# A change to a kernel

A Trainium2 kernel in raw Bass. Each change is traced through the code before it is run; then its result is given, and at the end why.

## The inputs

The reference program's inputs, by name, type and shape:

~~~text
L0_attn_x: float32 [8, 1024, 256]
L0_attn_Wq: float32 [256, 256]
L0_attn_Wk: float32 [256, 256]
L0_attn_Wv: float32 [256, 256]
L0_attn_Wo: float32 [256, 256]
L0_attn_Wa: float32 [256, 16]
L0_attn_ba: float32 [16]
L0_attn_Wb: float32 [256, 16]
L0_attn_bb: float32 [16]
L0_attn_Wgd: float32 [256, 128]
L0_attn_Wgu: float32 [128, 256]
L0_attn_rms_w: float32 [16, 16]
L0_attn_qcw: float32 [256, 4]
L0_attn_qcb: float32 [256]
L0_attn_kcw: float32 [256, 4]
L0_attn_kcb: float32 [256]
L0_attn_vcw: float32 [256, 4]
L0_attn_vcb: float32 [256]
L0_ffn_gate_w: float32 [256, 8]
L0_ffn_w1: float32 [8, 256, 512]
L0_ffn_b1: float32 [8, 512]
L0_ffn_ln1_g: float32 [8, 512]
L0_ffn_ln1_b: float32 [8, 512]
L0_ffn_w2: float32 [8, 512, 256]
L0_ffn_b2: float32 [8, 256]
L0_ffn_ln_g: float32 [256]
L0_ffn_ln_b: float32 [256]
~~~

## The kernel

This version passes the check below. Parts that the changes do not touch are left out, as marked.

~~~python
from contextlib import ExitStack
import concourse.bass as bass
from concourse import mybir
F32 = mybir.dt.float32
F16 = mybir.dt.float16
I32 = mybir.dt.int32
ALU = mybir.AluOpType
ACT = mybir.ActivationFunctionType
AX = mybir.AxisListType.X
P = 128
B, T, D = 8, 1024, 256
H, DH = 16, 16
E, HID = 8, 512
TB = 128
NB = T // TB
KC = D // P
MC = HID // P
TAPS = 4
HALO = TAPS - 1
GRP = 3 * KC
HB = B // 2
HT = HB * TB
SUB = HT // P
XS = 4
UNITS = 2 * E
GT = 8
NG = TB // GT
STEP = 9
LN_EPS = 1e-5
RMS_EPS = 1e-6
NORM_MIN = 1e-12
HEAD_STEPS = 3 * 2 + 2 + 3 * 3 + 6
GATE_STEPS = 10
GROUP_STEPS = GT * STEP + 5
BLOCK_STEPS = 2 + 3 * 3
MAGIC = float(0x5F3759DF)
def bass_delta_moe(nc, x, wqkv, cw, wab, wgd, wgu, wo, gate, w1, w2, b2, rows, cols, out):
    ctx = ExitStack()
    with ctx:
        def sb(name, shape, dt=F32):
            return ctx.enter_context(nc.sbuf_tensor(name, shape, dt))
        def ps(name, shape):
            return ctx.enter_context(nc.psum_tensor(name, shape, F32))
        def sem(name):
            return ctx.enter_context(nc.semaphore(name))
        qkv_dram = nc.dram_tensor("qkv_scratch", (2, 3, B, H * DH, TB), F32, kind="Internal").ap()
        ab_dram = nc.dram_tensor("ab_scratch", (2, 2, B, H, TB), F32, kind="Internal").ap()
        o_dram = nc.dram_tensor("o_scratch", (2, B, H * DH, TB), F32, kind="Internal").ap()
        ecol_dram = nc.dram_tensor("ecol_scratch", (E, P, 3 * MC), F32, kind="Internal").ap()
        w1_dram = nc.dram_tensor("w1_scratch", (E, P, 2 * KC * HID), F16, kind="Internal").ap()
# ... lines 51 to 53 left out
        minus_half = sb("minus_half", [P, P])
        CONSTS = (1.5, -1.0)
# ... lines 56 to 66 left out
        rows_sb = sb("rows_sb", [P, 2, D])
        NCOL = cols.shape[1]
# ... lines 69 to 72 left out
        ECOL = 3 * MC
# ... lines 74 to 78 left out
        junk = sb("junk", [P, D])
        stat = sb("stat", [P, XS, 6])
        acc = sb("acc", [P, 2, B, D])
# ... lines 82 to 98 left out
        head_tmp = sb("head_tmp", [P, DH, TB])
# ... lines 100 to 119 left out
        ecol_sb = sb("ecol_sb", [P, 2, 3, MC])
        share = sb("share", [P, 4, HB])
        hid = sb("hid", [P, 3, MC, HT])
        RAW = 2
        sq = sb("sq", [P, MC, HT])
        var_sb = sb("var_sb", [P, SUB])
        rstd = sb("rstd", [P, SUB])
        rstd_b = sb("rstd_b", [P, HT])
        y_sb = sb("y_sb", [P, SUB, D])
        oT = head_tmp
        oT_v = oT[:, :, :].rearrange("p (g b) t -> p g b t", g=KC)
        s_sb = sb("s_sb", [P, D])
        x_res = sb("x_res", [P, 2, D])
        fstat = sb("fstat", [P, 6])
        sq_flat = sq[:, :, :].rearrange("p m t -> p (m t)")
        gate_o = sq[:, 0:KC, :]
        gd_sb = sq[:, KC, :]
        z = sq_flat[:, 3 * HT:3 * HT + D]
        z2 = sq_flat[:, 3 * HT + D:3 * HT + 2 * D]
        stage = y_sb[:, :, :].rearrange("p c d -> p (c d)").rearrange("p (s t) -> p s t", s=2)
        ab_stage = hid[0:2 * H, 0, 0:2, :]
        xT32 = hid[:, 1, 0, :].rearrange("p (s k t) -> p s k t", s=2, k=KC)
        res = sb("res", [P, 2, D])
        pool_spare = sb("pool_spare", [P, 1])
        h_ps = ps("h_ps", [P, MC, HT])
        y_ps = ps("y_ps", [P, SUB, D])
        r_ps = ps("r_ps", [P, HT])
        m_ps = ps("m_ps", [P, HT])
# ... lines 148 to 163 left out
        HAND = 2
        FIRST = 1
        AHEAD = 2 * MC + 1
        N_CONST = 8 + len(CONSTS)
        N_IN = 13
        M_PREP, M_EXP, M_FIN = 2 * B + 2 * GRP + 2, 2, 2 * (3 + HB)
        def m_prep(tau):
            return 0 if isinstance(tau, int) and tau == 0 else tau * (M_PREP + M_EXP) + (tau - 1) * M_FIN
        def m_exp(tau):
            return (tau + 1) * M_PREP + tau * (M_EXP + M_FIN)
        def m_fin(tau):
            n_prep = NB if isinstance(tau, int) and tau == NB - 1 else tau + 2
            n_exp = NB if isinstance(tau, int) and tau == NB - 1 else tau + 2
            return n_prep * M_PREP + (tau + 1) * M_EXP + tau * M_FIN
        Y = 2 + UNITS
# ... lines 179 to 189 left out
        def schedule(eng, prep, experts, final):
            prep(0, 0)
            experts(0, 0)
            prep(1, 1)
            with eng.Fori(0, (NB - 2) // 2) as m:
                for j in range(2):
                    tau = m * 2 + (j + 1)
                    final(tau - 1, j % 2)
                    experts(tau, (j + 1) % 2)
                    prep(tau + 1, j % 2)
            final(NB - 2, 0)
            experts(NB - 1, 1)
            final(NB - 1, 1)
        def pipelined(first, turn, last):
            def of(eng):
                first()
                turn(0, 0)
                with eng.Fori(0, E // 2 - 1) as ep:
                    for j in range(1, 5):
                        turn(ep, j)
                for j in range(1, 4):
                    turn(E // 2 - 1, j)
                last()
            return of
        def tile_of(dram, tau, b):
            return dram[bass.ds(b, 1), bass.ds(tau * TB, TB), :].rearrange("o t d -> (o t) d")
        @block.sync
        def _(sp):
            sp.sem_inc(s["xn_ready"], XS)
            sp.sem_inc(s["res_done"], HAND)
            for t_ in ("y_full", "rb_sb", "step", "z_silu", "fsq"):
                sp.sem_inc(s[t_], FIRST)
            for o_ in out_s:
                sp.sem_inc(o_, 16 * FIRST)
            for t_ in ("h_done", "a_done"):
                sp.sem_inc(s[t_], AHEAD)
            sp.dma_start(cols_sb[:, :], cols).then_inc(s["w_in"], 16)
            sp.dma_start(rows_sb[:, :, :], rows.rearrange("(o r) d -> o r d", o=1).broadcast_to([P, 2, D])).then_inc(s["w_in"], 16)
            sp.dma_start(taps_b, cw.rearrange("(o k) c -> o k c", o=1).broadcast_to([P, TAPS, 3 * D])).then_inc(s["w_in"], 16)
            sp.dma_start(wqkv_raw, wqkv.rearrange("(k p) c -> p k c", p=P)).then_inc(s["w_in"], 16)
# ... lines 230 to 247 left out
            def prep(tau, par):
# ... lines 249 to 253 left out
                for g in range(GRP):
                    for half in range(2):
                        sp.wait_ge(s["m_free"], m_prep(tau) + 2 * B + g * 2 + half + 1)
                        dst = qkv_dram[par, g // KC, half * HB:(half + 1) * HB, (g % KC) * P:(g % KC + 1) * P, :]
                        sp.dma_start(dst.rearrange("b c t -> c b t"),
                                     stage[:, half, :].rearrange("p (b t) -> p b t", b=HB)).then_inc(qkv_out_s[half], 16)
                for half in range(2):
                    sp.wait_ge(s["m_free"], m_prep(tau) + 2 * B + 2 * GRP + half + 1)
                    for which in range(2):
                        dst = ab_dram[par, which, half * HB:(half + 1) * HB, :, :]
                        sp.dma_start(dst.rearrange("b h t -> h b t"),
                                     ab_stage[which * H:(which + 1) * H, half, :].rearrange("p (b t) -> p b t", b=HB)).then_inc(s["ab_out"], 16)
                for half in range(2):
                    sp.wait_ge(qkv_out_s[half], (tau + 1) * GRP * 16)
                sp.wait_ge(s["ab_out"], (tau + 1) * 4 * 16)
                if not (isinstance(tau, int) and tau < 2):
                    sp.wait_ge(s["o_ready"], tau - 1)
                if not (isinstance(tau, int) and tau < 1):
                    sp.wait_ge(s["head_step"], tau * HEAD_STEPS)
                for src, dst in ((1, kq[:, par, 0, :, :]), (0, kq[:, par, 1, :, :]), (2, bv[:, par, :, :])):
                    sp.dma_start(dst.rearrange("p d t -> p (d t)"),
                                 qkv_dram[par, src].rearrange("b (h d) t -> (b h) (d t)", h=H)).then_inc(s["heads_in"], 16)
                for which, dst in ((0, decay[:, par, :]), (1, beta[:, :])):
                    sp.dma_start(dst, ab_dram[par, which].rearrange("b h t -> (b h) t")).then_inc(s["heads_in"], 16)
            def experts(tau, par):
                with sp.Fori(0, E // 2) as ep:
                    for slot in range(2):
                        e = ep * 2 + slot
                        before = (tau * UNITS + ep * 4 + (slot * 2 - 2)) * MC
                        sp.wait_ge(s["h_done"], before + AHEAD)
                        sp.dma_start(w1_sb[:, slot, :, :, :].rearrange("p h k c -> p (h k c)"),
                                     w1_dram[bass.ds(e, 1)].rearrange("o p c -> (o p) c")).then_inc(w1_e_s[slot], 16)
                        sp.wait_ge(s["a_done"], before + AHEAD)
                        sp.dma_start(ecol_sb[:, slot, :, :].rearrange("p n m -> p (n m)"),
                                     ecol_dram[bass.ds(e, 1)].rearrange("o p c -> (o p) c")).then_inc(w1_e_s[slot], 16)
                        sp.wait_ge(s["y_full"], FIRST + tau * Y + ep * 4 + slot * 2)
                        sp.dma_start(w2_sb[:, slot, :, :],
                                     w2[bass.ds(e, 1)].rearrange("o (m p) d -> p (o m) d", p=P)).then_inc(w2_e_s[slot], 16)
            def final(tau, par):
                blocks_in = NB if isinstance(tau, int) and tau == NB - 1 else tau + 2
                sp.wait_ge(s["o_ready"], tau + 1)
                sp.dma_start(o_dram[par].rearrange("b (h j) t -> (b h) (j t)", h=H),
                             kq[:, par, 1, :, :].rearrange("p j t -> p (j t)")).then_inc(s["o_out"], 16)
                sp.wait_ge(s["o_out"], (tau + 1) * 16)
                sp.wait_ge(s["head_step"], blocks_in * HEAD_STEPS - (HEAD_STEPS - 3 * 2))
                for g in range(KC):
                    sp.dma_start(oT_v[:, g, :, :],
                                 o_dram[par].rearrange("b (g c) t -> g c b t", g=KC)[g]).then_inc(s["oT_in"], 16)
                with sp.Fori(0, B // 2) as bp:
                    for slot in range(2):
                        b = bp * 2 + slot
                        sp.wait_ge(s["res_done"], tau * B + b + 1)
                        sp.dma_start(x_res[:, slot, :], tile_of(x, tau, b)).then_inc(x_res_s[slot], 16)
                    for slot in range(2):
                        b = bp * 2 + slot
                        sp.wait_ge(s["res_done"], tau * B + b + HAND + 1)
                        sp.dma_start(tile_of(out, tau, b), res[:, slot, :]).then_inc(out_s[slot], 16)
            schedule(sp, prep, experts, final)
            for q in range(2):
                sp.wait_ge(out_s[q], (FIRST + NB * (B // 2)) * 16)
        @block.tensor
        def _(pe):
            def split3(out_, w_hi, w_lo, x_hi, x_lo, n, of):
                parts = ((w_hi, x_hi), (w_hi, x_lo), (w_lo, x_hi))
                for i, (a_, b_) in enumerate(parts):
                    last = nc.tensor.matmul(out_, a_, b_, start=(n == 0 and i == 0), stop=(n == of - 1 and i == 2))
                return last
            pe.wait_ge(s["const_ready"], N_CONST)
            pe.wait_ge(s["w_in"], N_IN * 16)
            nc.tensor.matmul(r_ps[:, 0:E * MC].rearrange("p (e m) -> p e m", m=MC), over_hid[:, :], b1_col, start=True, stop=True).then_inc(s["b1_ps"], 1)
            pe.wait_ge(s["setup_done"], 1)
            pe.wait_ge(s["b1_ready"], 1)
            def prep(tau, par):
                slots_ = (m_ps, r_ps)
                for bp in range(B // 2):
                    for slot in range(2):
                        i = m_prep(tau) + bp * 4 + slot
                        pe.wait_ge(s["xn_ready"], tau * B + bp * 2 + slot + XS + 1)
                        pe.wait_ge(s["m_free"], i - (1 if bp else slot))
                        for k in range(KC):
                            last = nc.tensor.transpose(slots_[slot][:, k * P:(k + 1) * P],
                                                       acc[:, par, bp * 2 + slot, k * P:(k + 1) * P], ident[:, :])
                        last.then_inc(s["m_full"], 1)
                    for slot in range(2):
                        pe.wait_ge(s["m_free"], m_prep(tau) + bp * 4 + slot + 1)
                        for k in range(KC):
                            last = nc.tensor.matmul(slots_[slot][:, 0:E], xT32[:, slot, k, :], gate_sb[:, k, :],
# ... lines 341 to 344 left out
                for g in range(GRP):
                    for half in range(2):
                        pe.wait_ge(s["m_free"], m_prep(tau) + 2 * B + g * 2 + half - 1)
                        o_ = slots_[half][:, :].rearrange("p (b t) -> p b t", b=HB)
                        for n in range(KC * TAPS):
# ... lines 350 to 355 left out
                for half in range(2):
                    pe.wait_ge(s["m_free"], m_prep(tau) + 2 * B + 2 * GRP + half - 1)
                    o_ = slots_[half][0:2 * H, :].rearrange("p (b t) -> p b t", b=HB)
                    for k in range(KC):
# ... lines 360 to 363 left out
            def experts(tau, par):
                pe.wait_ge(s["comb_ready"], tau + 1)
                for q in range(2):
                    i = m_exp(tau) + q
                    pe.wait_ge(s["m_free"], i)
                    nc.tensor.transpose(m_ps[:, 0:P], comb[:, par, q * HB:(q + 1) * HB, :].rearrange("p b c -> p (b c)"),
                                        ident[:, :]).then_inc(s["m_full"], 1)
                    pe.wait_ge(s["m_free"], i + 1)
                    pe.wait_ge(s["y_free"], tau * Y + q)
                    for b in range(HB):
                        if b > 0:
                            pe.wait_ge(s["b2_part"], (tau * 2 + q) * (HB - 1) + b)
                        nc.tensor.matmul(y_ps[:, b, :], combT[32 * b:32 * b + E, q, :], b2_sb[32 * b:32 * b + E, :],
                                         start=True, stop=True).then_inc(s["b2_part" if b < HB - 1 else "y_full"], 1)
                def h(ep, j, chunks):
                    slot, half = j // 2 % 2, j % 2
                    if half == 0 and 0 in chunks:
                        pe.wait_ge(w1_e_s[slot], (tau * (E // 2) + ep + j // 4 + 1) * 32)
                    if 0 in chunks:
                        pe.wait_ge(s["sq_done"], (tau * UNITS + ep * 4 + j) * MC)
                    rows_ = slice(half * HB, (half + 1) * HB)
                    for m in chunks:
                        for k in range(KC):
                            last = split3(h_ps[:, m, :].rearrange("p (b t) -> p b t", b=HB),
                                          w1_sb[:, slot, 0, k, m * P:(m + 1) * P], w1_sb[:, slot, 1, k, m * P:(m + 1) * P],
                                          xT_hi[:, par, k, rows_, HALO:], xT_lo[:, par, k, rows_, HALO:], k, KC)
                        last.then_inc(s["h_done"], 1)
                def turn(ep, j):
                    u = tau * UNITS + ep * 4 + j
                    pe.wait_ge(s["sq_sum"], u + 1)
                    pe.wait_ge(s["rb_sb"], FIRST + u)
                    for c in range(SUB):
                        last = nc.tensor.matmul(r_ps[:, c:c + 1], sq[:, 0, c * P:(c + 1) * P], over_hid[:, 0:1],
                                                start=True, stop=True)
                    last.then_inc(s["v_ps"], 1)
                    more = not (isinstance(ep, int) and ep * 4 + j == UNITS - 1)
                    if more:
                        h(ep, j + 1, range(0, MC // 2))
                    pe.wait_ge(s["v_rstd"], u + 1)
                    for c in range(SUB):
                        last = nc.tensor.matmul(r_ps[:, c * P:(c + 1) * P], rstd[:, c:c + 1].broadcast_to([P, P]), ident[:, :],
                                                start=True, stop=True)
                    last.then_inc(s["rb_ps"], 1)
                    if more:
                        h(ep, j + 1, range(MC // 2, MC))
                    if not (isinstance(ep, int) and ep * 4 + j == 0):
                        y(ep, j - 1)
                def y(ep, j):
                    slot, hs = j // 2 % 2, j % 2
                    if hs == 0:
                        pe.wait_ge(w2_e_s[slot], (tau * (E // 2) + ep + j // 4 + 1) * 16)
                    pe.wait_ge(s["a_done"], AHEAD + (tau * UNITS + ep * 4 + j + 1) * MC)
                    pe.wait_ge(s["y_free"], tau * Y + 2 + ep * 4 + j)
                    for c in range(SUB):
                        for m in range(MC):
                            last = nc.tensor.matmul(y_ps[:, c, :], hid[:, hs, m, c * P:(c + 1) * P], w2_sb[:, slot, m, :],
                                                    start=m == 0, stop=m == MC - 1)
                    last.then_inc(s["y_full"], 1)
                pipelined(lambda: h(0, 0, range(MC)), turn, lambda: y(E // 2 - 1, 3))(pe)
            def final(tau, par):
                for half in range(2):
                    i = m_fin(tau) + half * (3 + HB)
                    rows_ = slice(half * HB, (half + 1) * HB)
                    pe.wait_ge(s["m_free"], i)
                    for k in range(KC):
                        last = split3(m_ps[:, :].rearrange("p (b t) -> p b t", b=HB), wgd_hi[:, k, :], wgd_lo[:, k, :],
                                      xT_hi[:, par, k, rows_, HALO:], xT_lo[:, par, k, rows_, HALO:], k, KC)
                    last.then_inc(s["m_full"], 1)
                    for g in range(KC):
                        pe.wait_ge(s["m_free"], i + 1 + g)
                        nc.tensor.matmul(m_ps[:, :], wgu_sb[:, g * P:(g + 1) * P], gd_sb,
                                         start=True, stop=True).then_inc(s["m_full"], 1)
                    pe.wait_ge(s["og_done"], tau * 2 + half + 1)
                    for b in range(HB):
                        pe.wait_ge(s["m_free"], i + 3 + b)
                        for g in range(KC):
                            last = nc.tensor.matmul(m_ps[:, 0:D], gate_o[:, g, b * P:(b + 1) * P], wo_sb[:, g, :],
                                                    start=g == 0, stop=g == KC - 1)
                        last.then_inc(s["m_full"], 1)
            schedule(pe, prep, experts, final)
        @block.scalar
        def _(act):
            A = nc.scalar.activation
# ... lines 447 to 449 left out
            def prep(tau, par):
                def stats(b):
                    slot, n = b % XS, tau * B + b
                    act.wait_ge(x_in_s[slot], (tau * (B // XS) + b // XS + 1) * 16)
                    act.wait_ge(s["xstat"], n)
                    A(junk[:, :], x_in[:, slot, :], ACT.Identity, accum_out=stat[:, slot, 0:1]).then_inc(s["xsum"], 1)
                    act.wait_ge(s["xsum"], n + 1)
                    A(stat[:, slot, 1:2], stat[:, slot, 0:1], ACT.Copy, scale=-1.0 / D).then_inc(s["xneg"], 1)
                    act.wait_ge(s["xneg"], n + 1)
                    A(x_in[:, slot, :], x_in[:, slot, :], ACT.Identity, bias=stat[:, slot, 1:2]).then_inc(s["xctr"], 1)
                    act.wait_ge(s["xctr"], n + 1)
                    A(junk[:, :], x_in[:, slot, :], ACT.Square, accum_out=stat[:, slot, 2:3]).then_inc(s["xsq"], 1)
                    act.wait_ge(s["xsq"], n + 1)
                    A(stat[:, slot, 3:4], stat[:, slot, 2:3], ACT.Copy, scale=1.0 / D, bias=LN_EPS).then_inc(s["xstat"], 1)
                def norm(b):
                    act.wait_ge(s["xpow"], tau * B + b + 1)
                    A(acc[:, par, b, :], x_in[:, b % XS, :], ACT.Copy, scale=stat[:, b % XS, 4:5]).then_inc(s["xn_ready"], 1)
                slots_ = (m_ps, r_ps)
                for b in range(2):
# ... lines 469 to 471 left out
                for bp in range(B // 2):
# ... lines 473 to 476 left out
                    for slot in range(2):
# ... lines 478 to 481 left out
                        A(xT_hi[:, par, :, bp * 2 + slot, HALO:],
                          slots_[slot][:, 0:D].rearrange("p (k t) -> p k t", k=KC), ACT.Copy).then_inc(s["m_free"], 1)
                    for b in coming:
                        norm(b)
                    for slot in range(2):
                        act.wait_ge(s["m_full"], i + slot + 3)
                        A(logits[:, bp * 2 + slot, :], slots_[slot][:, 0:E], ACT.Copy).then_inc(s["m_free"], 1)
                act.wait_ge(s["y_added"], tau * Y)
                for g in range(GRP):
                    for half in range(2):
                        act.wait_ge(s["m_full"], m_prep(tau) + 2 * B + g * 2 + half + 1)
                        if not (isinstance(tau, int) and tau == 0 and g == 0):
                            act.wait_ge(qkv_out_s[half], (tau * GRP + g) * 16)
                        A(stage[:, half, :], slots_[half][:, :], ACT.Silu, bias=conv_b[:, g:g + 1]).then_inc(s["m_free"], 1)
                for half in range(2):
                    act.wait_ge(s["m_full"], m_prep(tau) + 2 * B + 2 * GRP + half + 1)
                    act.wait_ge(s["ab_out"], tau * 64)
                    A(ab_stage[:, half, :], slots_[half][0:2 * H, :], ACT.Sigmoid, bias=ab_b).then_inc(s["m_free"], 1)
            def experts(tau, par):
                for half in range(2):
# ... lines 502 to 506 left out
                for q in range(2):
                    i = m_exp(tau) + q
                    act.wait_ge(s["m_full"], i + 1)
                    A(combT[:, q, :], m_ps[:, 0:P], ACT.Copy).then_inc(s["m_free"], 1)
                    act.wait_ge(s["y_full"], FIRST + tau * Y + q + 1)
                    act.wait_ge(s["y_added"], tau * Y + q)
                    A(y_sb[:, :, :].rearrange("p c d -> p (c d)"), y_ps[:, :, :].rearrange("p c d -> p (c d)"),
                      ACT.Copy).then_inc(s["y_free"], 1)
                def evac(ep, j, m):
                    u = tau * UNITS + ep * 4 + j
                    act.wait_ge(s["h_done"], AHEAD + u * MC + m + 1)
                    b1_m = ecol_sb[:, j // 2 % 2, 2, m:m + 1]
                    A(hid[:, RAW, m, :], h_ps[:, m, :], ACT.Identity, bias=b1_m)
                    A(sq[:, m, :], h_ps[:, m, :], ACT.Square, bias=b1_m).then_inc(s["sq_done"], 1)
                def turn(ep, j):
                    u = tau * UNITS + ep * 4 + j
                    slot = j // 2 % 2
                    act.wait_ge(s["v_ps"], u + 1)
                    A(var_sb[:, :], r_ps[:, 0:SUB], ACT.Copy, bias=LN_EPS).then_inc(s["v_sb"], 1)
                    act.wait_ge(s["rb_ps"], u + 1)
                    A(rstd_b[:, :], r_ps[:, :], ACT.Copy).then_inc(s["rb_sb"], 1)
                    A(share[:, j % 4, :], comb[:, par, (j % 2) * HB:(j % 2 + 1) * HB, bass.ds(ep * 2 + j // 2, 1)].rearrange(
                        "p b o -> p (b o)"), ACT.Copy)
                    for m in range(MC):
                        act.wait_ge(s["t_done"], u * MC + m + 1)
                        A(hid[:, j % 2, m, :], hid[:, j % 2, m, :], ACT.Gelu, bias=ecol_sb[:, slot, 1, m:m + 1],
                          scale=ecol_sb[:, slot, 0, m:m + 1]).then_inc(s["a_done"], 1)
                        if not (isinstance(ep, int) and ep * 4 + j == UNITS - 1):
                            evac(ep, j + 1, m)
                    if not (isinstance(ep, int) and ep * 4 + j == 0):
                        y(ep, j - 1)
                def y(ep, j):
                    n = tau * Y + 2 + ep * 4 + j
                    act.wait_ge(s["y_full"], FIRST + n + 1)
                    act.wait_ge(s["y_added"], n)
                    for c in range(SUB):
                        last = A(y_sb[:, c, :], y_ps[:, c, :], ACT.Copy, scale=share[:, j % 4, c:c + 1])
                    last.then_inc(s["y_free"], 1)
                def first():
                    for m in range(MC):
                        evac(0, 0, m)
                pipelined(first, turn, lambda: y(E // 2 - 1, 3))(act)
            def final(tau, par):
                act.wait_ge(s["y_added"], (tau + 1) * Y)
                for half in range(2):
                    i = m_fin(tau) + half * (3 + HB)
                    act.wait_ge(s["m_full"], i + 1)
                    A(gd_sb, m_ps[:, :], ACT.Silu).then_inc(s["m_free"], 1)
                    for g in range(KC):
                        act.wait_ge(s["m_full"], i + 2 + g)
                        A(gate_o[:, g, :], m_ps[:, :], ACT.Sigmoid).then_inc(s["m_free"], 1)
                    for c in range(HB):
                        b = half * HB + c
                        n = tau * B + b
                        act.wait_ge(s["z_silu"], FIRST + n)
                        act.wait_ge(s["fsq"], FIRST + n)
                        A(junk[:, :], acc[:, par, b, :], ACT.Identity, accum_out=fstat[:, 0:1]).then_inc(s["fsum"], 1)
                        act.wait_ge(s["fsum"], n + 1)
                        A(fstat[:, 1:2], fstat[:, 0:1], ACT.Copy, scale=-1.0 / D).then_inc(s["fneg"], 1)
                        act.wait_ge(s["fneg"], n + 1)
                        A(z, acc[:, par, b, :], ACT.Identity, bias=fstat[:, 1:2]).then_inc(s["fctr"], 1)
                        act.wait_ge(s["fctr"], n + 1)
                        A(junk[:, :], z, ACT.Square, accum_out=fstat[:, 2:3]).then_inc(s["fsum2"], 1)
                        act.wait_ge(s["fsum2"], n + 1)
                        A(fstat[:, 3:4], fstat[:, 2:3], ACT.Copy, scale=1.0 / D, bias=LN_EPS).then_inc(s["fsq"], 1)
                        act.wait_ge(s["m_full"], i + 4 + c)
                        act.wait_ge(s["res_done"], n + HAND)
                        A(s_sb[:, :], m_ps[:, 0:D], ACT.Copy).then_inc(s["m_free"], 1)
                        act.wait_ge(s["frstd"], n + 1)
                        A(z, z, ACT.Copy, scale=fstat[:, 4:5]).then_inc(s["z_norm"], 1)
                        act.wait_ge(s["z_ready"], n + 1)
                        A(z2, z, ACT.Silu).then_inc(s["z_silu"], 1)
            schedule(act, prep, experts, final)
        @block.gpsimd
        def _(pool):
            G = nc.gpsimd
            G.memset(ident[:, :], 0.0).then_inc(s["const_ready"], 1)
            G.memset(over_hid[:, :], 1.0 / HID).then_inc(s["const_ready"], 1)
            G.memset(below[:, :, :], 1.0).then_inc(s["const_ready"], 1)
            G.memset(minus_half[:, :], -0.5).then_inc(s["const_ready"], 1)
            G.memset(comb[:, :, :, :], 0.0).then_inc(s["const_ready"], 1)
            for n_, v_ in enumerate(CONSTS):
                G.memset(consts[:, n_:n_ + 1], v_).then_inc(s["const_ready"], 1)
            G.memset(combT[:, :, :], 0.0).then_inc(s["const_ready"], 1)
            pool.wait_ge(s["const_ready"], 3)
            G.affine_select(out=ident[:, :], in_=ident[:, :], compare_op=ALU.not_equal, fill=1.0, base=0,
                            pattern=[[-1, P]], channel_multiplier=1).then_inc(s["const_ready"], 1)
            G.affine_select(out=below[:, :, :], in_=below[:, :, :], compare_op=ALU.is_gt, fill=0.0, base=0,
                            pattern=[[1, E], [-1, E]], channel_multiplier=0).then_inc(s["const_ready"], 1)
            pool.wait_ge(s["w_in"], N_IN * 16)
            n = 0
            def split(hi, lo, full):
                nonlocal n
                G.tensor_copy(hi, full).then_inc(s["wsplit"], 1)
                pool.wait_ge(s["wsplit"], n + 1)
                G.tensor_tensor(lo, full, hi, ALU.subtract).then_inc(s["wsplit"], 1)
                n += 2
            for k in range(KC):
                for tap in range(TAPS):
                    pool.wait_ge(s["wsplit"], n)
                    G.tensor_tensor(wtap, wqkv_raw[:, k, :], taps_b[:, tap, :], ALU.mult).then_inc(s["wsplit"], 1)
                    n += 1
                    pool.wait_ge(s["wsplit"], n)
                    split(wp_hi[:, k, tap, :], wp_lo[:, k, tap, :], wtap)
            split(wab_hi[:, :, :], wab_lo[:, :, :], wab_raw)
            split(wgd_hi[:, :, :], wgd_lo[:, :, :], wgd_raw)
            for g in range(KC):
                G.tensor_scalar(wo_sb[:, g, :], wo_sb[:, g, :], rms_col[:, g:g + 1], None, ALU.mult).then_inc(s["wsplit"], 1)
                n += 1
            G.memset(xT_hi[:, 1, :, :, TB:], 0.0).then_inc(s["wsplit"], 1)
            G.memset(xT_lo[:, 1, :, :, TB:], 0.0).then_inc(s["wsplit"], 1)
            n += 2
            pool.wait_ge(s["wsplit"], n)
            G.memset(o_n[:, 0:1], 0.0).then_inc(s["setup_done"], 1)
            def prep(tau, par):
                for n_, part in enumerate((xT_hi, xT_lo)):
                    G.tensor_copy(part[:, par, :, :, 0:HALO], part[:, 1 - par, :, :, TB:]).then_inc(s["halo_done"], 1)
                def rstd_of(b):
                    slot, n = b % XS, tau * B + b
                    pool.wait_ge(s["xstat"], n + 1)
                    G.tensor_tensor(stat[:, slot, 4:5], stat[:, slot, 3:4], minus_half[:, 0:1], ALU.pow).then_inc(s["xpow"], 1)
                for b in range(2):
                    rstd_of(b)
                for bp in range(B // 2):
                    for b in range(bp * 2 + 2, min(bp * 2 + 4, B)):
                        rstd_of(b)
                    for slot in range(2):
                        b = bp * 2 + slot
                        pool.wait_ge(s["m_free"], m_prep(tau) + bp * 4 + slot + 1)
                        G.tensor_tensor(xT_lo[:, par, :, b, HALO:], xT32[:, slot, :, :],
                                        xT_hi[:, par, :, b, HALO:], ALU.subtract).then_inc(s["x_lo"], 1)
            def experts(tau, par):
                def add(n, half):
                    pool.wait_ge(s["y_free"], n + 1)
                    pool.wait_ge(s["y_added"], n)
                    a_ = acc[:, par, half * HB:(half + 1) * HB, :]
                    G.tensor_tensor(a_, a_, y_sb[:, :, :], ALU.add).then_inc(s["y_added"], 1)
                for q in range(2):
                    add(tau * Y + q, q)
                def sums(ep, j):
                    u = tau * UNITS + ep * 4 + j
                    for q in range(2):
                        pool.wait_ge(s["sq_done"], u * MC + 2 * q + 2)
                        G.tensor_tensor(sq[:, 2 * q, :], sq[:, 2 * q, :], sq[:, 2 * q + 1, :], ALU.add).then_inc(s["sq_part"], 1)
                    pool.wait_ge(s["sq_part"], u * 2 + 2)
                    G.tensor_tensor(sq[:, 0, :], sq[:, 0, :], sq[:, 2, :], ALU.add).then_inc(s["sq_sum"], 1)
                def turn(ep, j):
                    u = tau * UNITS + ep * 4 + j
                    pool.wait_ge(s["v_sb"], u + 1)
                    G.tensor_tensor(rstd[:, :], var_sb[:, :], minus_half[:, 0:SUB], ALU.pow).then_inc(s["v_rstd"], 1)
                    pool.wait_ge(s["rb_sb"], FIRST + u + 1)
                    for m in range(MC):
                        G.tensor_tensor(hid[:, j % 2, m, :], hid[:, RAW, m, :], rstd_b[:, :], ALU.mult).then_inc(s["t_done"], 1)
                    if not (isinstance(ep, int) and ep * 4 + j == UNITS - 1):
                        sums(ep, j + 1)
                    if not (isinstance(ep, int) and ep * 4 + j == 0):
                        y(ep, j - 1)
                def y(ep, j):
                    add(tau * Y + 2 + ep * 4 + j, j % 2)
                pipelined(lambda: sums(0, 0), turn, lambda: y(E // 2 - 1, 3))(pool)
            def final(tau, par):
                pool.wait_ge(s["oT_in"], (tau + 1) * 32)
                for half in range(2):
                    i = m_fin(tau) + half * (3 + HB)
                    for g in range(KC):
                        pool.wait_ge(s["m_free"], i + 2 + g)
                        last = G.tensor_tensor(gate_o[:, g, :].rearrange("p (b t) -> p b t", b=HB),
                                               gate_o[:, g, :].rearrange("p (b t) -> p b t", b=HB),
                                               oT_v[:, g, half * HB:(half + 1) * HB, :], ALU.mult)
                    last.then_inc(s["og_done"], 1)
                    for c in range(HB):
                        b = half * HB + c
                        n = tau * B + b
                        f0 = n * 2
                        def wait(k_):
                            pool.wait_ge(s["fstep"], f0 + k_)
                        pool.wait_ge(s["fsq"], FIRST + n + 1)
                        G.tensor_tensor(fstat[:, 4:5], fstat[:, 3:4], minus_half[:, 0:1], ALU.pow).then_inc(s["frstd"], 1)
                        pool.wait_ge(s["z_norm"], n + 1)
                        G.tensor_tensor(z, z, rows_sb[:, 0, :], ALU.mult).then_inc(s["fstep"], 1)
                        wait(1)
                        G.tensor_tensor(z, z, rows_sb[:, 1, :], ALU.add).then_inc(s["z_ready"], 1)
                        pool.wait_ge(s["z_silu"], FIRST + n + 1)
                        pool.wait_ge(s["m_free"], i + 4 + c)
                        pool.wait_ge(x_res_s[c % 2], (tau * (B // 2) + b // 2 + 1) * 16)
                        pool.wait_ge(out_s[c % 2], (FIRST + tau * (B // 2) + b // 2) * 16)
                        G.tensor_tensor(z2, z2, s_sb[:, :], ALU.mult).then_inc(s["fstep"], 1)
                        wait(2)
                        G.tensor_tensor(res[:, c % 2, :], z2, x_res[:, c % 2, :], ALU.add).then_inc(s["res_done"], 1)
            schedule(pool, prep, experts, final)
        @block.vector
        def _(dve):
            V = nc.vector
            d = [0]
            def setup(ins):
                ins.then_inc(s["dsetup"], 1)
                d[0] += 1
                dve.wait_ge(s["dsetup"], d[0])
# ... lines 705 to 729 left out
            def heads(tau, par):
# ... lines 731 to 733 left out
                def go(ins):
                    ins.then_inc(s["head_step"], 1)
                    n[0] += 1
                    dve.wait_ge(s["head_step"], hs + n[0])
                def dot(out_, a_, b_):
                    go(V.tensor_tensor(head_tmp[:, :, :], a_, b_, ALU.mult))
                    go(V.tensor_reduce(out_, head_tmp[:, :, :].rearrange("p d t -> p t d"), AX, ALU.add))
# ... lines 741 to 762 left out
                def go(ins):
                    ins.then_inc(s["dgate"], 1)
                    n[0] += 1
                    dve.wait_ge(s["dgate"], gs + n[0])
                def bc(ap, shape, where):
                    return ap.rearrange(where, o=1).broadcast_to(shape)
# ... lines 769 to 790 left out
            def recurrence(tau, par):
# ... lines 792 to 794 left out
                with dve.Fori(0, NG) as grp:
                    base = (tau * NG + grp) * GROUP_STEPS
                    n = [0]
                    def do(ins):
                        ins.then_inc(s["step"], 1)
                        n[0] += 1
                        return n[0]
                    def done(k_):
                        dve.wait_ge(s["step"], FIRST + base + k_)
# ... lines 804 to 829 left out
                    def per_token(ap):
                        return ap[:, par, ts_].rearrange("p (t o) -> p t o", o=1).broadcast_to([P, GT, DH])
# ... lines 832 to 845 left out
                def go(ins):
                    ins.then_inc(s["block_step"], 1)
                    n[0] += 1
                    dve.wait_ge(s["block_step"], bs + n[0])
# ... lines 850 to 863 left out
def kernel(**inputs):
# ... lines 865 to 869 left out
    def by_partition(v, chunks):
        return v.reshape(chunks, P).T
# ... lines 872 to 888 left out
    for name, v in arrays.items():
        v = np.ascontiguousarray(v)
        maps[f"in_{name}"] = v
        args.append(nc.dram_tensor(f"in_{name}", v.shape, mybir.dt.from_np(v.dtype), kind="ExternalInput").ap())
    out = nc.dram_tensor("out_0", f["x"].shape, F32, kind="ExternalOutput").ap()
# ... lines 894 to 897 left out
~~~

## The check

Each version is built for the chip and then run in the instruction-level simulator with its race detector on. The run must end, and the outputs must be finite and agree with the reference within bounds. A version can fail by a data race, a semaphore race, a deadlock, NaN or inf, wrong values, a read of memory that it has not written, or a refusal by the build. The simulator fills memory that was never written with NaN and refuses most reads of bytes that still belong to an earlier tile. The race detector takes semaphore waits and drains, with what follows from them, as order. Queue order serves between TensorE's matmuls and transposes, except in the row-tile case below; on another engine it does not order a compute instruction's write after an earlier compute instruction's read, whatever the distance. It also counts as data races, when nothing orders them, two engines on one PSUM bank and 32-partition quadrant, reads included; two matmuls from different row tiles of one tiling mode into one bank and quadrant; and two Pool instructions in which different Q7 cores both read or both write the same 16 partitions, the cores being counted from each operand's start partition. A wait on an engine's compute instruction covers its earlier compute instructions. Most reads of SBUF or PSUM bytes last written under another tensor's name are refused, padding included.

## Change 1, to the kernel above

~~~diff
--- before.py
+++ after.py
@@ -126,16 +126,14 @@
         rstd = sb("rstd", [P, SUB])
         rstd_b = sb("rstd_b", [P, HT])
         y_sb = sb("y_sb", [P, SUB, D])
-        oT = head_tmp
-        oT_v = oT[:, :, :].rearrange("p (g b) t -> p g b t", g=KC)
-        s_sb = sb("s_sb", [P, D])
+        oT_v = hid[:, RAW, :, :].rearrange("p m (b t) -> p (m b) t", t=TB).rearrange("p (g b) t -> p g b t", g=KC)
+        z = hid[:, 1, 1, :].rearrange("p (s d) -> p s d", s=2)
+        z2 = hid[:, 1, 2, :].rearrange("p (s d) -> p s d", s=2)
+        s_sb = hid[:, 1, 3, :].rearrange("p (s d) -> p s d", s=2)
         x_res = sb("x_res", [P, 2, D])
-        fstat = sb("fstat", [P, 6])
-        sq_flat = sq[:, :, :].rearrange("p m t -> p (m t)")
+        fstat = sb("fstat", [P, 2, 6])
         gate_o = sq[:, 0:KC, :]
         gd_sb = sq[:, KC, :]
-        z = sq_flat[:, 3 * HT:3 * HT + D]
-        z2 = sq_flat[:, 3 * HT + D:3 * HT + 2 * D]
         stage = y_sb[:, :, :].rearrange("p c d -> p (c d)").rearrange("p (s t) -> p s t", s=2)
         ab_stage = hid[0:2 * H, 0, 0:2, :]
         xT32 = hid[:, 1, 0, :].rearrange("p (s k t) -> p s k t", s=2, k=KC)
@@ -217,7 +215,8 @@
         def _(sp):
             sp.sem_inc(s["xn_ready"], XS)
             sp.sem_inc(s["res_done"], HAND)
-            for t_ in ("y_full", "rb_sb", "step", "z_silu", "fsq"):
+            sp.sem_inc(s["z_silu"], HAND)
+            for t_ in ("y_full", "rb_sb", "step", "fsq"):
                 sp.sem_inc(s[t_], FIRST)
             for o_ in out_s:
                 sp.sem_inc(o_, 16 * FIRST)
@@ -269,7 +268,7 @@
                 if not (isinstance(tau, int) and tau < 2):
                     sp.wait_ge(s["o_ready"], tau - 1)
                 if not (isinstance(tau, int) and tau < 1):
-                    sp.wait_ge(s["head_step"], tau * HEAD_STEPS)
+                    sp.wait_ge(s["head_step"], tau * HEAD_STEPS - 2)
                 for src, dst in ((1, kq[:, par, 0, :, :]), (0, kq[:, par, 1, :, :]), (2, bv[:, par, :, :])):
                     sp.dma_start(dst.rearrange("p d t -> p (d t)"),
                                  qkv_dram[par, src].rearrange("b (h d) t -> (b h) (d t)", h=H)).then_inc(s["heads_in"], 16)
@@ -290,12 +289,12 @@
                         sp.dma_start(w2_sb[:, slot, :, :],
                                      w2[bass.ds(e, 1)].rearrange("o (m p) d -> p (o m) d", p=P)).then_inc(w2_e_s[slot], 16)
             def final(tau, par):
-                blocks_in = NB if isinstance(tau, int) and tau == NB - 1 else tau + 2
                 sp.wait_ge(s["o_ready"], tau + 1)
                 sp.dma_start(o_dram[par].rearrange("b (h j) t -> (b h) (j t)", h=H),
                              kq[:, par, 1, :, :].rearrange("p j t -> p (j t)")).then_inc(s["o_out"], 16)
                 sp.wait_ge(s["o_out"], (tau + 1) * 16)
-                sp.wait_ge(s["head_step"], blocks_in * HEAD_STEPS - (HEAD_STEPS - 3 * 2))
+                if isinstance(tau, int) and tau == NB - 1:
+                    sp.wait_ge(s["t_done"], NB * UNITS * MC)
                 for g in range(KC):
                     sp.dma_start(oT_v[:, g, :, :],
                                  o_dram[par].rearrange("b (g c) t -> g c b t", g=KC)[g]).then_inc(s["oT_in"], 16)
@@ -398,14 +397,14 @@
                     last.then_inc(s["v_ps"], 1)
                     more = not (isinstance(ep, int) and ep * 4 + j == UNITS - 1)
                     if more:
-                        h(ep, j + 1, range(0, MC // 2))
+                        h(ep, j + 1, range(0, 1))
                     pe.wait_ge(s["v_rstd"], u + 1)
                     for c in range(SUB):
                         last = nc.tensor.matmul(r_ps[:, c * P:(c + 1) * P], rstd[:, c:c + 1].broadcast_to([P, P]), ident[:, :],
                                                 start=True, stop=True)
                     last.then_inc(s["rb_ps"], 1)
                     if more:
-                        h(ep, j + 1, range(MC // 2, MC))
+                        h(ep, j + 1, range(1, MC))
                     if not (isinstance(ep, int) and ep * 4 + j == 0):
                         y(ep, j - 1)
                 def y(ep, j):
@@ -529,10 +528,10 @@
                         "p b o -> p (b o)"), ACT.Copy)
                     for m in range(MC):
                         act.wait_ge(s["t_done"], u * MC + m + 1)
+                        if not (isinstance(ep, int) and ep * 4 + j == UNITS - 1):
+                            evac(ep, j + 1, m)
                         A(hid[:, j % 2, m, :], hid[:, j % 2, m, :], ACT.Gelu, bias=ecol_sb[:, slot, 1, m:m + 1],
                           scale=ecol_sb[:, slot, 0, m:m + 1]).then_inc(s["a_done"], 1)
-                        if not (isinstance(ep, int) and ep * 4 + j == UNITS - 1):
-                            evac(ep, j + 1, m)
                     if not (isinstance(ep, int) and ep * 4 + j == 0):
                         y(ep, j - 1)
                 def y(ep, j):
@@ -548,6 +547,20 @@
                 pipelined(first, turn, lambda: y(E // 2 - 1, 3))(act)
             def final(tau, par):
                 act.wait_ge(s["y_added"], (tau + 1) * Y)
+                def stats(b):
+                    n, slot = tau * B + b, b % 2
+                    st = fstat[:, slot, :]
+                    act.wait_ge(s["z_silu"], HAND + n - 1)
+                    act.wait_ge(s["fsq"], FIRST + n)
+                    A(junk[:, :], acc[:, par, b, :], ACT.Identity, accum_out=st[:, 0:1]).then_inc(s["fsum"], 1)
+                    act.wait_ge(s["fsum"], n + 1)
+                    A(st[:, 1:2], st[:, 0:1], ACT.Copy, scale=-1.0 / D).then_inc(s["fneg"], 1)
+                    act.wait_ge(s["fneg"], n + 1)
+                    A(z[:, slot, :], acc[:, par, b, :], ACT.Identity, bias=st[:, 1:2]).then_inc(s["fctr"], 1)
+                    act.wait_ge(s["fctr"], n + 1)
+                    A(junk[:, :], z[:, slot, :], ACT.Square, accum_out=st[:, 2:3]).then_inc(s["fsum2"], 1)
+                    act.wait_ge(s["fsum2"], n + 1)
+                    A(st[:, 3:4], st[:, 2:3], ACT.Copy, scale=1.0 / D, bias=LN_EPS).then_inc(s["fsq"], 1)
                 for half in range(2):
                     i = m_fin(tau) + half * (3 + HB)
                     act.wait_ge(s["m_full"], i + 1)
@@ -555,27 +568,19 @@
                     for g in range(KC):
                         act.wait_ge(s["m_full"], i + 2 + g)
                         A(gate_o[:, g, :], m_ps[:, :], ACT.Sigmoid).then_inc(s["m_free"], 1)
+                    stats(half * HB)
                     for c in range(HB):
                         b = half * HB + c
                         n = tau * B + b
-                        act.wait_ge(s["z_silu"], FIRST + n)
-                        act.wait_ge(s["fsq"], FIRST + n)
-                        A(junk[:, :], acc[:, par, b, :], ACT.Identity, accum_out=fstat[:, 0:1]).then_inc(s["fsum"], 1)
-                        act.wait_ge(s["fsum"], n + 1)
-                        A(fstat[:, 1:2], fstat[:, 0:1], ACT.Copy, scale=-1.0 / D).then_inc(s["fneg"], 1)
-                        act.wait_ge(s["fneg"], n + 1)
-                        A(z, acc[:, par, b, :], ACT.Identity, bias=fstat[:, 1:2]).then_inc(s["fctr"], 1)
-                        act.wait_ge(s["fctr"], n + 1)
-                        A(junk[:, :], z, ACT.Square, accum_out=fstat[:, 2:3]).then_inc(s["fsum2"], 1)
-                        act.wait_ge(s["fsum2"], n + 1)
-                        A(fstat[:, 3:4], fstat[:, 2:3], ACT.Copy, scale=1.0 / D, bias=LN_EPS).then_inc(s["fsq"], 1)
+                        act.wait_ge(s["frstd"], n + 1)
+                        A(z[:, c % 2, :], z[:, c % 2, :], ACT.Copy, scale=fstat[:, c % 2, 4:5]).then_inc(s["z_norm"], 1)
+                        if c + 1 < HB:
+                            stats(b + 1)
                         act.wait_ge(s["m_full"], i + 4 + c)
-                        act.wait_ge(s["res_done"], n + HAND)
-                        A(s_sb[:, :], m_ps[:, 0:D], ACT.Copy).then_inc(s["m_free"], 1)
-                        act.wait_ge(s["frstd"], n + 1)
-                        A(z, z, ACT.Copy, scale=fstat[:, 4:5]).then_inc(s["z_norm"], 1)
+                        act.wait_ge(s["res_done"], n - 1 + HAND)
+                        A(s_sb[:, c % 2, :], m_ps[:, 0:D], ACT.Copy).then_inc(s["m_free"], 1)
                         act.wait_ge(s["z_ready"], n + 1)
-                        A(z2, z, ACT.Silu).then_inc(s["z_silu"], 1)
+                        A(z2[:, c % 2, :], z[:, c % 2, :], ACT.Silu).then_inc(s["z_silu"], 1)
             schedule(act, prep, experts, final)
         @block.gpsimd
         def _(pool):
@@ -666,6 +671,9 @@
                 pipelined(lambda: sums(0, 0), turn, lambda: y(E // 2 - 1, 3))(pool)
             def final(tau, par):
                 pool.wait_ge(s["oT_in"], (tau + 1) * 32)
+                def rstd_of(b):
+                    pool.wait_ge(s["fsq"], FIRST + tau * B + b + 1)
+                    G.tensor_tensor(fstat[:, b % 2, 4:5], fstat[:, b % 2, 3:4], minus_half[:, 0:1], ALU.pow).then_inc(s["frstd"], 1)
                 for half in range(2):
                     i = m_fin(tau) + half * (3 + HB)
                     for g in range(KC):
@@ -674,25 +682,24 @@
                                                gate_o[:, g, :].rearrange("p (b t) -> p b t", b=HB),
                                                oT_v[:, g, half * HB:(half + 1) * HB, :], ALU.mult)
                     last.then_inc(s["og_done"], 1)
+                    rstd_of(half * HB)
                     for c in range(HB):
                         b = half * HB + c
                         n = tau * B + b
-                        f0 = n * 2
-                        def wait(k_):
-                            pool.wait_ge(s["fstep"], f0 + k_)
-                        pool.wait_ge(s["fsq"], FIRST + n + 1)
-                        G.tensor_tensor(fstat[:, 4:5], fstat[:, 3:4], minus_half[:, 0:1], ALU.pow).then_inc(s["frstd"], 1)
+                        zc, z2c = z[:, c % 2, :], z2[:, c % 2, :]
                         pool.wait_ge(s["z_norm"], n + 1)
-                        G.tensor_tensor(z, z, rows_sb[:, 0, :], ALU.mult).then_inc(s["fstep"], 1)
-                        wait(1)
-                        G.tensor_tensor(z, z, rows_sb[:, 1, :], ALU.add).then_inc(s["z_ready"], 1)
-                        pool.wait_ge(s["z_silu"], FIRST + n + 1)
+                        G.tensor_tensor(zc, zc, rows_sb[:, 0, :], ALU.mult).then_inc(s["fstep"], 1)
+                        pool.wait_ge(s["fstep"], n * 2 + 1)
+                        G.tensor_tensor(zc, zc, rows_sb[:, 1, :], ALU.add).then_inc(s["z_ready"], 1)
+                        if c + 1 < HB:
+                            rstd_of(b + 1)
+                        pool.wait_ge(s["z_silu"], HAND + n + 1)
                         pool.wait_ge(s["m_free"], i + 4 + c)
                         pool.wait_ge(x_res_s[c % 2], (tau * (B // 2) + b // 2 + 1) * 16)
                         pool.wait_ge(out_s[c % 2], (FIRST + tau * (B // 2) + b // 2) * 16)
-                        G.tensor_tensor(z2, z2, s_sb[:, :], ALU.mult).then_inc(s["fstep"], 1)
-                        wait(2)
-                        G.tensor_tensor(res[:, c % 2, :], z2, x_res[:, c % 2, :], ALU.add).then_inc(s["res_done"], 1)
+                        G.tensor_tensor(z2c, z2c, s_sb[:, c % 2, :], ALU.mult).then_inc(s["fstep"], 1)
+                        pool.wait_ge(s["fstep"], n * 2 + 2)
+                        G.tensor_tensor(res[:, c % 2, :], z2c, x_res[:, c % 2, :], ALU.add).then_inc(s["res_done"], 1)
             schedule(pool, prep, experts, final)
         @block.vector
         def _(dve):
~~~

### Trace

1. The diff, in order.
- Aliases: `oT_v` leaves `head_tmp` for `hid[:, RAW]`. `z`, `z2`, `s_sb` become two-slot views in `hid[:, 1, 1..3]`. `fstat` gains a slot dimension.
- Start values: `z_silu` starts at HAND = 2 instead of 1.
- sync prep: the `head_step` threshold falls by 2.
- sync final: the `head_step` wait goes, and a `t_done` wait is added for the last block only.
- TensorE: `h` is split 1 + 3 instead of 2 + 2.
- ScalarE experts: `evac` precedes Gelu.
- ScalarE final: `stats` runs one row ahead, with slot `b % 2`.
- Pool final: `rstd_of` runs one row ahead, and the operands are slotted.

2. Shapes. `hid[:, RAW]` is 4 x 512 = 2048 fp32, viewed as 16 x 128 and then g=2, b=8, t=128. This matches the old `[P, 16, 128]`. Each of `hid[:, 1, 1]`, `[.., 2]` and `[.., 3]` is 512 = 2 x 256. `ab_stage` is `hid[0:32, 0, 0:2]` and `xT32` is `hid[:, 1, 0]`, so no two of these views overlap. All are fp32 SBUF starting at partition 0. Buffers only disappear, so space falls. Every new view keeps the name `hid`, and each is written before it is read.

3. Can the oT DMA hit RAW while Pool still reads it for the t products? For tau = 0, sync runs prep(1) before final(0). There it waits `m_free >= m_prep(1) + 2*B + 2*GRP + half + 1`. Those increments are ScalarE's sigmoids in prep(1), issued after experts(0), where ScalarE waited `t_done` for the last unit's four chunks. RAW's last readers are therefore done. Middle blocks and final(6) have the same shape, because prep(7) precedes final(6). final(7) has no prep before it, and the new wait `NB * UNITS * MC` = 8*16*4 = 512 is exactly the total of `t_done`, which has no start value. Closed.

4. RAW in the other direction: `evac(0, 0, m)` of the next block writes it. Pool's reads of `oT_v` end with `og_done`. TensorE waits on it and raises `m_full`, and ScalarE waits on that in final, before experts. The DMA itself is covered by Pool's `oT_in` wait.

5. z, z2 and s_sb in `hid[:, 1]`. The last TensorE reads there are `y(E//2-1, 3)`. ScalarE's `y_added >= (tau+1)*Y` at the start of final follows `y_full` and `y_free`, so those reads are done. After final, Pool's turn(0, 1) rewrites `hid[:, 1]`. Its own last read of z2 is the `res` add. Queue order alone does not cover a later write, but `add` for q=1 waits `y_added` from the q=0 add, a later Pool instruction, and that wait covers the `res` add. ScalarE's last Silu was awaited through `z_silu`.

6. Does `evac` before Gelu overwrite something live? `evac(u+1, m)` writes RAW m after `t_done >= u*MC+m+1`, so Pool has read it. It writes sq m after ScalarE's `v_ps` wait for u, which follows both the Pool sums and TensorE's reads of `sq[:, 0]`. It reads `h_ps[m]` after `h_done`.
The `ecol_sb` reload for the expert starting at unit v waits for units up to v-3 in `a_done`. For v=4 that is (4-2)*4+9 = 17 against a start of 9, i.e. 8 Gelus, units 0 and 1. The evacs of units 0 and 1 are earlier on ScalarE, so slot 0 is free.
`share` is still written before the Gelu that TensorE awaits.

7. Could that order lock up? `evac(u+1, 1)` to `evac(u+1, 3)` need h chunks 1..3. TensorE issues them after `v_rstd` and the `rb_ps` matmuls, and before `y(j-1)`. Their only other needs are `sq_done` for all of u, already met, and w1. w1 for v=u+1 needs Gelus through u-2, complete before ScalarE's turn(u). sync's preceding w2 wait needs `y_full` through unit v-5, also past. `h` raises `h_done` four times per unit as before, and only the range containing 0 carries the waits. Closed.

8. Final rows, by hand.
- n=0: `stats` waits `z_silu >= 1` (value 2) and `fsq >= 1`, then raises `fsq` to 2. Pool's `rstd_of` waits 2 and raises `frstd`. ScalarE scales z slot 0.
- `stats(1)` waits `z_silu >= 2` and `fsq >= 2`, both held. ScalarE then copies s_sb slot 0 after `res_done >= 1`, waits `z_ready`, and runs Silu, giving 3. Pool awaits `fsq` 3 only after `z_ready` 1, and ScalarE has already issued `stats(1)`. No cycle.
- n=1: `stats(2)` waits `z_silu >= 3`, so Silu 0 has read z slot 0.
- n=2: `res_done >= 3` against a start of 2 means row 0 is finished, so s_sb slot 0 and z2 slot 0 are free.
- n=4 (half 1): `stats(4)` waits `z_silu >= 5`, three Silus, rows 0..2, so slot 0 is free. c%2 equals b%2 because HB=4.
- The last row of the last block, n=63: Pool waits `z_silu >= 66` = 2+64, which is reached.

9. fstat. ScalarE rewrites `st[:, 0:4]` for n after `frstd` of n-2 was awaited. Pool writes column 4 of row n after `fsq` of n, a ScalarE instruction later than the scaling that read column 4 of n-2. `junk` is guarded by `fsum`, `fsum2` and `fsq`. The start value of `z_silu` is one increment of 2. ScalarE's first Silu follows its own wait for at least 1, so no other increment can meet that wait.

10. fstep: 2n+1 and 2n+2 match two increments per row, with `pow` on `frstd`. Pool's write of z after `z_norm` and of z2 after `z_silu` are ordered. `gate_o` and `gd_sb` stay in sq, and z no longer shares it. `m_free` keeps 3+HB increments per half in the same order.

11. Removal of the sync final `head_step` wait. Its threshold was (tau+2)*23-17, six steps into the next heads call, which protected `head_tmp`. oT no longer lies there, so the purpose is gone. A wait left on the VectorE side would only be superfluous.

12. Prep's threshold: does `tau*23 - 2` let a DMA overwrite a live operand? `kq[:, par]`, `bv[:, par]` and `decay[:, par]` belong to the other parity from heads(tau-1), and recurrence(tau-2) is closed by `o_ready >= tau-1`. `beta[:, :]` has one buffer. It is free only if the last two steps of heads(tau-1) do not read it. Those steps are left out. `head_step` is awaited step by step through `go`, so step 21 covers steps 1..21. The recurrence cannot be a reader under the old threshold either. This stays open, without visible evidence of a fault.

13. Forecast: no fault follows from the printed lines. The riskiest new access is the oT DMA into `hid[:, RAW]`, closed by prep's `m_free` waits and, for the last block, by `t_done` 512. The residual risk is a data race on `beta` through the threshold lowered by 2. A pass is expected.

Verdict before the run: it passes the check (chance of passing: 77 in 100).

### Result

The version passed the check.

## Why change 1 passed

A near version failed with a data race:

~~~text
RaceCondition: Single-core race (core 0)
WRITE(hid) without proper synchronization with prior op READ(hid) which is Pool instruction #1663, but this WRITE is only synchronized with Pool instructions through #1635. The current op is SDMA packets on HWDGE queue of SP (qSPDynamicHW) engines 0,1,2,3,4,5,6,7,8,9,10,11,12,13,14,15 (#596 on engine 0).
Prior Instruction I-10669 :  PL TensorTensor wait:S[rb_sb]>=129 out=[dt.float32@hid_set+2048:[[6144, 128], [1, 512]]] in=[dt.float32@hid_set+4096:[[6144, 128], [1, 512]], dt.float32@rstd_b_set:[[512, 128], [1, 512]]] op=AluOpType.mult  update:S[t_done]++1
[cut]
~~~

From that version to this one:

~~~diff
--- before.py
+++ after.py
@@ -294,4 +294,6 @@
                              kq[:, par, 1, :, :].rearrange("p j t -> p (j t)")).then_inc(s["o_out"], 16)
                 sp.wait_ge(s["o_out"], (tau + 1) * 16)
+                if isinstance(tau, int) and tau == NB - 1:
+                    sp.wait_ge(s["t_done"], NB * UNITS * MC)
                 for g in range(KC):
                     sp.dma_start(oT_v[:, g, :, :],
~~~

The access that could most easily have broken is the sync DMA into `oT_v`, now `hid[:, RAW]`, which Pool still reads in the t products. For tau = 0 to 6, `prep(tau + 1, ...)` precedes `final(tau, ...)` on sync. Its `m_free` waits follow ScalarE's sigmoids, issued after ScalarE awaited the last `t_done` of block tau.

`final(NB - 1, 1)` has no such prep, so only `sp.wait_ge(s["t_done"], NB * UNITS * MC)` closes it: 8 * 16 * 4 = 512, the whole count.

The near version lacks exactly that wait. Its message names a Pool multiply reading `hid_set+4096`, which is `hid[:, RAW, 0, :]`, with `wait:S[rb_sb]>=129`. As the wait is `FIRST + u + 1`, u = 127, the last unit of block 7. The write was synchronized with Pool only through #1635, while the read is #1663. The writer is given as SDMA packets on SP's queue, likely one of the two `oT_v` loads.

The deciding rule comes from the message and the check: a DMA write needs semaphore order after another engine's read. The Trainium skill's DMA page likewise places a DMA's waits on the issuing sequencer. In the kernel before the change `oT` was `head_tmp`, so this pair did not exist. Either version on a chip: not run.

The trace in hindsight. The forecast was right. Step 3 decided it: prep's `m_free` waits cover blocks 0 to 6 and the 512 count of `t_done` covers block 7, which is the fault the near version shows. One sentence is false, without effect on the verdict: step 2 says that buffers only disappear, but `fstat` grows from `[P, 6]` to `[P, 2, 6]`, 6 more fp32 per partition. Its conclusion that space falls still holds, because the separate `s_sb` of 256 fp32 per partition is gone. Recounted and in agreement: 17 against 9 for the `ecol_sb` reload in step 6, the values 3, 5 and 66 in step 8, and the 23 head steps in steps 11 and 12. Step 12 rested on left-out lines of heads and recurrence. The pass settles for the simulator that the threshold lowered by 2 exposes no reader of `beta` in this run, and settles nothing about the chip. The statement in step 11 about the purpose of the old `head_step` wait also leaned on the partly left-out heads code.

To carry over. When a DMA destination is moved onto a buffer that another engine reads, check each place in the block schedule, above all the last block, where the prep whose waits gave the order to the earlier blocks is missing.
